# Semaphore waits that guard reuse of the three PSUM units in the fill and drain slots of the pipeline

A Trainium2 kernel in raw Bass, reviewed for correctness before it was run.

## The reference

~~~python
import numpy as np
import jax
import jax.numpy as jnp
def _softmax(x, axis=-1):
    return jax.nn.softmax(x, axis=axis)
def _gelu(x):
    return jax.nn.gelu(x, approximate=True)
def _silu(x):
    return jax.nn.silu(x)
def _sigmoid(x):
    return jax.nn.sigmoid(x)
def _layernorm(x, axis=-1, eps=1e-5):
    m = jnp.mean(x, axis=axis, keepdims=True)
    v = jnp.var(x, axis=axis, keepdims=True)
    return (x - m) / jnp.sqrt(v + eps)
def _scatter_add(tgt, idx, src, axis=0):
    return tgt.at[idx].add(src)
def _segment_sum(src, seg, n):
    return jax.ops.segment_sum(src, seg, n)
kernel_name = 'mk_conv_preact_d1_conv_nchw128_fff1d3'
def setup_inputs(seed: int = 0):
    np.random.seed(seed)
    _w = jnp.asarray
    def _rec_inputs():
        import jax
        import jax.numpy as jnp
        _gk = jax.random.key(seed)
        x = -0.0003972 + 0.9999 * jax.random.normal(jax.random.fold_in(_gk, 1), (64, 128, 64, 25), jnp.float32)
        return x
    x = _rec_inputs()
    def _L0_conv_setup():
        import jax, jax.numpy as jnp
        import numpy as np
        N_HEAD = 8
        key = jax.random.key(seed)
        ks = jax.random.split(key, 5)
        N, C, T, V = (64, 128, 64, 25)
        x = jax.random.normal(ks[0], (N, C, T, V), dtype=jnp.float32)
        Wa = jax.random.normal(ks[1], (C, C), dtype=jnp.float32) * (1.0 / np.sqrt(C))
        ba = jax.random.normal(ks[2], (C,), dtype=jnp.float32) * 0.01
        Wp = jax.random.normal(ks[3], (C, C), dtype=jnp.float32) * (1.0 / np.sqrt(C))
        bp = jax.random.normal(ks[4], (C,), dtype=jnp.float32) * 0.01
        temp = jnp.ones((N_HEAD, 1), dtype=jnp.float32)
        denom_bias = jnp.zeros((N_HEAD, 1, 1), dtype=jnp.float32)
        return {'x': x, 'Wa': Wa, 'ba': ba, 'Wp': Wp, 'bp': bp, 'temp': temp, 'denom_bias': denom_bias}
    _L0_conv_all = _L0_conv_setup()
    _L0_conv_in = {k: v for k, v in _L0_conv_all.items() if k in ('Wa', 'ba', 'Wp', 'bp', 'temp', 'denom_bias', )}
    del _L0_conv_all
    return {
        "x": x,
        "L0_conv_Wa": _L0_conv_in["Wa"],
        "L0_conv_ba": _L0_conv_in["ba"],
        "L0_conv_Wp": _L0_conv_in["Wp"],
        "L0_conv_bp": _L0_conv_in["bp"],
        "L0_conv_temp": _L0_conv_in["temp"],
        "L0_conv_denom_bias": _L0_conv_in["denom_bias"],
    }
def reference(x, L0_conv_Wa, L0_conv_ba, L0_conv_Wp, L0_conv_bp, L0_conv_temp, L0_conv_denom_bias):
    import jax
    import jax.numpy as jnp
    def _L0_conv_ref(x, Wa, ba, Wp, bp, temp, denom_bias):
        import jax, jax.numpy as jnp
        import numpy as np
        N_HEAD = 8
        N, C, T, V = x.shape
        H = N_HEAD
        hd = C // H
        res = x
        w = jnp.einsum('nctv,oc->notv', x, Wa) + ba[None, :, None, None]
        w = w.reshape(N, H, hd, T, V).transpose(0, 1, 3, 4, 2).reshape(N, H, T * V, hd)
        w_sq = w * w
        denom = jnp.maximum(jnp.cumsum(w_sq, axis=2), 1e-12)
        w_normed = w_sq / denom + denom_bias
        tmp = jnp.sum(w_normed, axis=-1) * temp
        Pi = jax.nn.softmax(tmp, axis=2)
        dots = jnp.cumsum(w_sq * Pi[..., None], axis=2) / (jnp.cumsum(Pi, axis=2) + 1e-08)[..., None]
        attn = 1.0 / (1.0 + dots)
        y = -(w * Pi[..., None]) * attn
        y = y.reshape(N, H, T, V, hd).transpose(0, 1, 4, 2, 3).reshape(N, C, T, V)
        y = jnp.einsum('nctv,oc->notv', y, Wp) + bp[None, :, None, None]
        y = y + res
        return jax.nn.relu(y)
    def _gn(v, G=32, eps=1e-5):
        B_, C_, H_, W_ = v.shape
        g = v.reshape(B_, G, C_ // G, H_, W_)
        m = jnp.mean(g, axis=(2, 3, 4), keepdims=True)
        s = jnp.var(g, axis=(2, 3, 4), keepdims=True)
        return ((g - m) / jnp.sqrt(s + eps)).reshape(v.shape)
    def _ln_c(v, eps=1e-6):
        m = jnp.mean(v, axis=1, keepdims=True)
        s = jnp.var(v, axis=1, keepdims=True)
        return (v - m) / jnp.sqrt(s + eps)
    def _ln_t(v, eps=1e-5):
        m = jnp.mean(v, axis=-1, keepdims=True)
        s = jnp.var(v, axis=-1, keepdims=True)
        return (v - m) / jnp.sqrt(s + eps)
    def _to_tokens(v):
        B_, C_, H_, W_ = v.shape
        return v.reshape(B_, C_, H_ * W_).transpose(0, 2, 1)
    def _from_tokens(t, like):
        B_, C_, H_, W_ = like.shape
        return t.transpose(0, 2, 1).reshape(B_, C_, H_, W_)
    x = x + _L0_conv_ref(_gn(x), L0_conv_Wa, L0_conv_ba, L0_conv_Wp, L0_conv_bp, L0_conv_temp, L0_conv_denom_bias)
    return x
_drawn_inputs = setup_inputs
def setup_inputs(seed=0):
    import zlib
    import numpy as np
    out = dict(_drawn_inputs(seed))
    spreads = {'L0_conv_temp': (1.0, 0.6), 'L0_conv_denom_bias': (0.0, 2.0)}
    factors = {'L0_conv_Wa': 25.622, 'L0_conv_ba': 200.0, 'L0_conv_Wp': 25.876, 'L0_conv_bp': 8.0}
    for name, (base, spread) in spreads.items():
        noise = np.random.default_rng([zlib.crc32(name.encode()), seed]).standard_normal(out[name].shape)
        drawn = base * np.exp(spread * noise) if base else spread * noise
        out[name] = jnp.asarray(drawn.astype(out[name].dtype))
    for name, factor in factors.items():
        out[name] = (out[name] * factor).astype(out[name].dtype)
    return out
~~~

## The kernel before

This version failed with a data race:

~~~text
PsumBankConflict: PSUM bank conflict (core 0): DVE READ(unit0) and the earlier PE WRITE(unit0) both use PSUM bank 0, partitions 0-31, and nothing orders them: the earlier instruction is PE instruction #3193 and engine DVE is only synchronized with PE instructions through #3188. Two engines may not access one 2048-byte PSUM bank within the same 32-partition quadrant at the same time, reads included and whether or not their bytes overlap (here partitions 0-127 on PE and 0-127 on DVE): the bank is one single-ported RAM per partition and the hardware does not arbitrate. On trn2 the NEFF runs to completion and NRT reports TRAINIUM_NC_ERROR_TYPE_PSUM_COLLISION (NRT_EXEC_COMPLETED_WITH_ERR, code 1004), a colliding read can return corrupted data and a colliding Activation or DVE write is mostly dropped; measured for every pairing of a PE write, an Activation read or write and a DVE read or write in one block, clean across quadrants and across banks. Order the two with a semaphore wait, or put them on different banks. (neuron-cc's scheduler fences such pairs, in a pass concourse does not run; Tile serializes the accesses to each PSUM bank.)
Prior Instruction I-1719 :  PE Matmult wait:S[residual_done]>=64 out=[dt.float32@unit0_set:[[1024, 128], [1, 512]]] in=[dt.float32@x7_set:[[1600, 128], [1, 512]], dt.float32@residual7_set:[[128, 128], [1, 128]]] start_tensor_calc=True stop_tensor_calc=False tile_size=(128, 128) tile_position=(0, 0) 
[cut]
~~~

~~~python
import concourse.bass as bass
from concourse import mybir
from contextlib import ExitStack
N, C, T, V = 64, 128, 64, 25
TV = T * V
HEADS, GROUPS = 8, 32
HD = C // HEADS
BATCH, QUARTERS, EIGHTHS, PARTS = 2, 4, 8, 3
Q, EI = TV // QUARTERS, TV // EIGHTHS
HALF = TV // 2
RING = 8
STAT, WIDE, HEAD, SOFT, SCAN, MULT, PROJ = 0, 1, 2, 4, 5, 6, 7
SLOTS = N + PROJ
GN_EPS, CUM_EPS, DENOM_MIN = 1e-5, 1e-8, 1e-12
FLOOR = 2.0 ** -64
LN_SCALE = 2.0 ** -32
MATRICES = ["ident", "group4", "mean_spread", "before", "same", "same_eps", "first_eps", "shift"]
BANK = 512
def pieces(lo, hi):
    out = []
    while lo < hi:
        end = min(hi, (lo // BANK + 1) * BANK)
        out.append((lo, end))
        lo = end
    return out
def conv_preact(nc, x, wa_t, wp_t, chan, rows, mats, sel, pick, group32, out):
    f32, bf16 = mybir.dt.float32, mybir.dt.bfloat16
    ALU, ACT, AX = mybir.AluOpType, mybir.ActivationFunctionType, mybir.AxisListType
    x_v = x.rearrange("n c t v -> n c (t v)")
    out_v = out.rearrange("n c t v -> n c (t v)")
    with ExitStack() as ctx:
        def sb(name, shape, dtype=f32):
            return ctx.enter_context(nc.sbuf_tensor(name, shape, dtype))
        def sem(name):
            return ctx.enter_context(nc.semaphore(name))
        xt = [sb(f"x{i}", [C, TV]) for i in range(RING)]
        wt = [sb(f"w{i}", [C, TV]) for i in range(RING)]
        wsq1 = [sb(f"wsq1_{i}", [C, TV]) for i in range(RING)]
        wsq = [sb(f"wsq{i}", [C, TV]) for i in range(2)]
        cum = [sb(f"cum{i}", [C, TV]) for i in range(2)]
        wa_sb, wp_sb = sb("wa", [C, C]), sb("wp", [C, C])
        wa_scaled = [sb(f"wa_scaled{i}", [C, C]) for i in range(2)]
        residual = [sb(f"residual{i}", [C, C]) for i in range(RING)]
        m_sb = sb("mats", [C, len(MATRICES), C])
        mat = {name: m_sb[:, i, :] for i, name in enumerate(MATRICES)}
        sel_f = sb("sel_f", [PARTS * 32, 2 * BATCH, C])
        sel_sb = sb("sel", [PARTS * 32, 2 * BATCH, C], bf16)
        pick_sb = sb("pick", [C, 2 * BATCH, 32])
        headw = sb("headw", [C, 2 * BATCH, 32])
        group_sb = sb("group32", [C, GROUPS])
        chan_sb = sb("chan", [C, 3])
        rows_sb = sb("rows", [C, 2 + EIGHTHS])
        c_row = sb("c_row", [C, 1])
        eps_gn = sb("eps_gn", [C, 1])
        gsum = sb("gsum", [C, RING])
        negm = sb("negm", [C, RING])
        ssq = sb("ssq", [C, RING])
        lvar = sb("lvar", [C, RING])
        rstd = sb("rstd", [C, RING])
        rstd1 = sb("rstd1", [C, RING])
        nmr = sb("nmr", [C, RING])
        bias_w = sb("bias_w", [C, RING])
        bias_o = sb("bias_o", [C, RING])
        E = sb("E", [C, EI])
        Ef = sb("Ef", [C, EI + 1])
        D = sb("D", [C, EI])
        spread_f = sb("spread_f", [C, 2, EI])
        rest = sb("rest", [C, 2, EI])
        parts = sb("parts", [C, PARTS, 2 * EI], bf16)
        stack = [sb(f"stack{i}", [PARTS * 32, QUARTERS, 2 * EI], bf16) for i in range(2)]
        rho, Nr = spread_f[:, 0, :], spread_f[:, 1, :]
        qmax, qmax8, rmax, ebias, esum = (sb("qmax", [C, 1]), sb("qmax8", [C, EIGHTHS]), sb("rmax", [C, 1]),
                                          sb("ebias", [C, 1]), sb("esum", [C, 1]))
        sums = sb("sums", [C, 2])
        nrs = sb("nrs", [C, 1])
        units = [ctx.enter_context(nc.psum_tensor(f"unit{i}", [C, 2 * BANK], f32)) for i in range(3)]
        head_ps = ctx.enter_context(nc.psum_tensor("head_ps", [C, BANK], f32))
        stat_ps = ctx.enter_context(nc.psum_tensor("stat_ps", [C, BANK], f32))
        N_UNITS, W_UNITS, O_UNITS, R_UNITS = (2, 0), (1, 2), (0, 1), (0, 1)
        consts_loaded, setup_dve = sem("consts_loaded"), sem("setup_dve")
        x_loaded = [sem(f"x_loaded{i}") for i in range(RING)]
        stored = [sem(f"stored{i}") for i in range(RING)]
        gsum_ps, gsum_done, mean_ps, negm_done = sem("gsum_ps"), sem("gsum_done"), sem("mean_ps"), sem("negm_done")
        ssq_done, var_ps, lvar_done, rstd_done = sem("ssq_done"), sem("var_ps"), sem("lvar_done"), sem("rstd_done")
        nmr_done, bias_o_done, bias_ps, bias_w_done = (sem("nmr_done"), sem("bias_o_done"), sem("bias_ps"),
                                                       sem("bias_w_done"))
        wa_scaled_done, rstd1_done, residual_done = sem("wa_scaled_done"), sem("rstd1_done"), sem("residual_done")
        w_ps, wsq_done, w_done = sem("w_ps"), sem("wsq_done"), sem("w_done")
        cum_done, clamp_done, lncum_done, rcum_done = (sem("cum_done"), sem("clamp_done"), sem("lncum_done"),
                                                       sem("rcum_done"))
        wsq1_done, ratio_done, head_done = sem("wsq1_done"), sem("ratio_done"), sem("head_done")
        qmax_done, qmax8_done, qmax_ps, rmax_done, ebias_done = (sem("qmax_done"), sem("qmax8_done"), sem("qmax_ps"),
                                                                 sem("rmax_done"), sem("ebias_done"))
        e_done, floor_done, sums_ps, sums_done, d_done = (sem("e_done"), sem("floor_done"), sem("sums_ps"),
                                                          sem("sums_done"), sem("d_done"))
        prev_done, nrs_done, neg_done, re_done, rho_done, q_done, n_done = (sem("prev_done"), sem("nrs_done"), sem("neg_done"), sem("re_done"),
                                                                  sem("rho_done"), sem("q_done"), sem("n_done"))
        hi_done, rest_done, mid_done, lo_done = sem("hi_done"), sem("rest_done"), sem("mid_done"), sem("lo_done")
        stacked = [sem("stacked0"), sem("stacked1")]
        pool_passed = sem("pool_passed")
        rho_ps, g_done, lng_done, rg_done = sem("rho_ps"), sem("g_done"), sem("lng_done"), sem("rg_done")
        n_ps, wn_done, y_done, o_ps, o_done = sem("n_ps"), sem("wn_done"), sem("y_done"), sem("o_ps"), sem("o_done")
        loads = [(wa_sb, wa_t), (wp_sb, wp_t), (m_sb, mats), (sel_f, sel), (pick_sb, pick), (group_sb, group32),
                 (chan_sb, chan), (rows_sb, rows)]
        SETUP = 16 * len(loads)
        def halves(h):
            return slice(h * HALF, (h + 1) * HALF)
        def run_slots(eng, slot, last_turn=N // RING):
            for k in range(RING):
                slot(k, 0, k, lambda lag, k=k: k - lag >= 0)
            with eng.Fori(1, last_turn) as turn:
                for u in range(RING):
                    slot(turn * RING + u, turn, u, lambda lag: True)
            for k in range(last_turn * RING, SLOTS):
                slot(k, k // RING, k % RING, lambda lag, k=k: k - lag < N)
        def batches(turn, u):
            return turn * (RING // BATCH) + ((u - SOFT) // BATCH + 1)
        def softmax_slot(u, there):
            return u % BATCH == 0 and there(SOFT)
        block = ctx.enter_context(nc.Block())
        @block.sync
        def _(sp):
            for t, src in loads:
                sp.dma_start(t[:], src).then_inc(consts_loaded, 16)
            for n in range(RING):
                sp.dma_start(xt[n][:, :], x_v[n, :, :]).then_inc(x_loaded[n], 16)
            def slot(k, turn, u, there):
                if there(PROJ):
                    up = (u - PROJ) % RING
                    sp.wait_ge(o_done, 2 * (k - PROJ) + 2)
                    sp.dma_start(out_v[k - PROJ, :, :], xt[up][:, :]).then_inc(stored[up], 16)
                    if not isinstance(k, int) or k + 1 < N:
                        sp.wait_ge(stored[up], 16 * (turn + (u - PROJ) // RING + 1))
                        sp.dma_start(xt[up][:, :], x_v[k + 1, :, :]).then_inc(x_loaded[up], 16)
                if softmax_slot(u, there):
                    b1 = batches(turn, u)
                    at = (u // BATCH) % 2
                    sp.wait_ge(lo_done, b1)
                    if there(PROJ):
                        sp.wait_ge(n_ps, 2 * (k - PROJ) + 2)
                    for p in range(PARTS):
                        for j in range(QUARTERS):
                            sp.dma_start(stack[at][32 * p:32 * p + 32, j, :],
                                         parts[32 * j:32 * j + 32, p, :]).then_inc(stacked[at], 16)
            run_slots(sp, slot, N // RING - 1)
            for u in range(RING):
                sp.wait_ge(stored[u], 16 * (N // RING))
        @block.tensor
        def _(pe):
            pe.wait_ge(consts_loaded, SETUP)
            pe.wait_ge(setup_dve, 4)
            def slot(k, turn, u, there):
                softmax = softmax_slot(u, there)
                b1 = batches(turn, u)
                def spread(lag, which, done_sem, unit_of, free):
                    s, at = (u - lag) % BATCH, ((u - lag + SOFT) // BATCH) % 2
                    rows_done = QUARTERS * PARTS * 16
                    pe.wait_ge(stacked[at], rows_done * (turn * (RING // BATCH // 2) + ((u - lag) // BATCH // 2 + 1)))
                    for h in range(2):
                        free(h)
                        for odd in range(2):
                            for j in (2 * h, 2 * h + 1):
                                start = (2 * (j % 2) + odd) * EI
                                for lo, hi in pieces(start, start + EI):
                                    src = which * EI + lo - start
                                    last = nc.tensor.matmul(units[unit_of[h]][:, lo:hi],
                                                            sel_sb[:, odd * BATCH + s, :],
                                                            stack[at][:, j, src:src + hi - lo], start=True,
                                                            stop=True, skip_group_check=True)
                        last.then_inc(done_sem, 1)
                def spread_n():
                    def free(h):
                        if h == 0 and there(HEAD):
                            pe.wait_ge(w_done, 2 * (k - HEAD) + 2)
                        if h == 1:
                            pe.wait_ge(g_done, 2 * (k - MULT) + 1)
                    spread(MULT, 1, n_ps, N_UNITS, free)
                def spread_rho():
                    def free(h):
                        if there(PROJ):
                            pe.wait_ge(o_done, 2 * (k - PROJ) + h + 1)
                    spread(SCAN, 0, rho_ps, R_UNITS, free)
                def wide():
                    pe.wait_ge(wa_scaled_done, k - WIDE + 1)
                    for h in range(2):
                        if there(MULT):
                            if h == 0:
                                pe.wait_ge(g_done, 2 * (k - MULT) + 2)
                            else:
                                pe.wait_ge(wn_done, 2 * (k - MULT) + 1)
                        for lo, hi in pieces(0, HALF):
                            last = nc.tensor.matmul(units[W_UNITS[h]][:, lo:hi], wa_scaled[(u - WIDE) % 2][:, :],
                                                    xt[(u - WIDE) % RING][:, h * HALF + lo:h * HALF + hi],
                                                    start=True, stop=True)
                        last.then_inc(w_ps, 1)
                def project(h):
                    up = (u - PROJ) % RING
                    if h == 0:
                        pe.wait_ge(residual_done, k - PROJ + 1)
                        if there(MULT):
                            pe.wait_ge(wn_done, 2 * (k - MULT) + 2)
                    elif there(WIDE):
                        pe.wait_ge(w_done, 2 * (k - WIDE) + 1)
                    cuts = pieces(0, HALF)
                    for lo, hi in cuts:
                        nc.tensor.matmul(units[O_UNITS[h]][:, lo:hi], residual[up][:, :],
                                         xt[up][:, h * HALF + lo:h * HALF + hi], start=True, stop=False)
                    if h == 0:
                        pe.wait_ge(y_done, k - PROJ + 1)
                    for lo, hi in cuts:
                        last = nc.tensor.matmul(units[O_UNITS[h]][:, lo:hi], wp_sb[:, :],
                                                wt[up][:, h * HALF + lo:h * HALF + hi], start=False, stop=True)
                    last.then_inc(o_ps, 1)
                def heads():
                    s = (u - HEAD) % BATCH
                    pe.wait_ge(ratio_done, k - HEAD + 1)
                    if s == 0 and there(SOFT):
                        pe.wait_ge(sums_done, b1)
                        pe.wait_ge(prev_done, b1)
                    for odd in range(2):
                        for j in range(QUARTERS):
                            at = (2 * j + odd) * EI
                            last = nc.tensor.matmul(head_ps[32 * j:32 * j + 32, 0:EI],
                                                    headw[:, odd * BATCH + s, :],
                                                    cum[(u - HEAD) % 2][:, at:at + EI],
                                                    start=(s == 0 and odd == 0), stop=(s == BATCH - 1 and odd == 1),
                                                    skip_group_check=True)
                    last.then_inc(head_done, 1)
                def row_max():
                    pe.wait_ge(qmax8_done, b1)
                    nc.tensor.matmul(head_ps[:, EI:EI + EIGHTHS], mat["same"], qmax8[:, :], start=True, stop=True,
                                     skip_group_check=True).then_inc(qmax_ps, 1)
                def row_sums():
                    pe.wait_ge(floor_done, b1)
                    col = head_ps[:, Q:Q + 1]
                    nc.tensor.matmul(col, mat["before"], esum[:, :], start=True, stop=False, skip_group_check=True)
                    nc.tensor.matmul(col, mat["same_eps"], esum[:, :], start=False, stop=True, skip_group_check=True)
                    nc.tensor.matmul(head_ps[:, Q + 1:Q + 2], mat["same"], esum[:, :], start=True, stop=True,
                                     skip_group_check=True)
                    col = head_ps[:, Q + 2:Q + 3]
                    nc.tensor.matmul(col, mat["shift"], Ef[:, EI:EI + 1], start=True, stop=False,
                                     skip_group_check=True)
                    nc.tensor.matmul(col, mat["first_eps"], esum[:, :], start=False, stop=True,
                                     skip_group_check=True).then_inc(sums_ps, 1)
                def group_sums():
                    pe.wait_ge(x_loaded[u], (turn + 1) * 16)
                    if there(STAT + 1):
                        pe.wait_ge(bias_w_done, k)
                    for j in range(QUARTERS):
                        last = nc.tensor.matmul(stat_ps[32 * j:32 * j + 32, 0:Q], group_sb[:, :],
                                                xt[u][:, j * Q:(j + 1) * Q], start=True, stop=True,
                                                skip_group_check=True)
                    last.then_inc(gsum_ps, 1)
                def group_mean():
                    pe.wait_ge(gsum_done, k + 1)
                    nc.tensor.matmul(stat_ps[:, Q:Q + 1], mat["mean_spread"], gsum[:, u:u + 1], start=True,
                                     stop=True, skip_group_check=True).then_inc(mean_ps, 1)
                def group_var():
                    pe.wait_ge(ssq_done, k + 1)
                    nc.tensor.matmul(stat_ps[:, Q + 1:Q + 2], mat["group4"], ssq[:, u:u + 1], start=True,
                                     stop=True, skip_group_check=True).then_inc(var_ps, 1)
                def bias():
                    pe.wait_ge(nmr_done, k + 1)
                    nc.tensor.matmul(stat_ps[:, Q + 2:Q + 3], wa_sb[:, :], nmr[:, u:u + 1], start=True, stop=True,
                                     skip_group_check=True).then_inc(bias_ps, 1)
                if there(MULT):
                    spread_n()
                if there(WIDE):
                    wide()
                if softmax:
                    row_max()
                if there(STAT):
                    group_sums()
                if there(PROJ):
                    project(0)
                if there(STAT):
                    group_mean()
                if softmax:
                    row_sums()
                if there(PROJ):
                    project(1)
                if there(STAT):
                    group_var()
                if there(HEAD):
                    heads()
                if there(SCAN):
                    spread_rho()
                if there(STAT):
                    bias()
            run_slots(pe, slot)
        @block.scalar
        def _(act):
            act.preload_act_table_set("natural_log_exp_and_others")
            act.wait_ge(setup_dve, 4)
            def slot(k, turn, u, there):
                b1 = batches(turn, u)
                m, um = k - WIDE, (u - WIDE) % RING
                c = cum[(u - WIDE) % 2]
                g = wsq1[(u - MULT) % RING]
                if there(MULT):
                    act.wait_ge(g_done, 2 * (k - MULT) + 2)
                    act.activation(g[:, :], g[:, :], ACT.Ln, scale=LN_SCALE).then_inc(lng_done, 1)
                    act.wait_ge(lng_done, k - MULT + 1)
                    act.activation(g[:, :], g[:, :], ACT.Exp, scale=-1.0).then_inc(rg_done, 1)
                if there(WIDE):
                    act.wait_ge(bias_w_done, m + 1)
                    if there(WIDE + 2):
                        act.wait_ge(ratio_done, m - 1)
                    if there(PROJ + 1):
                        act.wait_ge(o_ps, 2 * (k - PROJ - 1) + 2)
                    for h in range(2):
                        act.wait_ge(w_ps, 2 * m + h + 1)
                        ps = units[W_UNITS[h]][:, 0:HALF]
                        act.activation(wsq[um % 2][:, halves(h)], ps, ACT.Square,
                                       bias=bias_w[:, um:um + 1]).then_inc(wsq_done, 1)
                        act.activation(wt[um][:, halves(h)], ps, ACT.Identity,
                                       bias=bias_w[:, um:um + 1]).then_inc(w_done, 1)
                if softmax_slot(u, there):
                    act.wait_ge(ebias_done, b1)
                    act.activation(E[:, :], head_ps[:, 0:EI], ACT.Exp, bias=ebias[:, :],
                                   accum_out=esum[:, :]).then_inc(e_done, 1)
                if there(STAT):
                    act.wait_ge(negm_done, k + 1)
                    act.activation(wsq1[u][:, :], xt[u][:, :], ACT.Square, bias=negm[:, u:u + 1],
                                   accum_out=ssq[:, u:u + 1]).then_inc(ssq_done, 1)
                if there(WIDE):
                    act.wait_ge(clamp_done, m + 1)
                    act.activation(c[:, :], c[:, :], ACT.Ln).then_inc(lncum_done, 1)
                if there(STAT):
                    act.wait_ge(var_ps, k + 1)
                    act.activation(lvar[:, u:u + 1], stat_ps[:, Q + 1:Q + 2], ACT.Ln, bias=eps_gn[:, :],
                                   scale=1.0 / (C // GROUPS * TV)).then_inc(lvar_done, 1)
                    act.wait_ge(lvar_done, k + 1)
                    act.activation(rstd[:, u:u + 1], lvar[:, u:u + 1], ACT.Exp, scale=-0.5).then_inc(rstd_done, 1)
                if there(WIDE):
                    act.wait_ge(lncum_done, m + 1)
                    act.activation(c[:, :], c[:, :], ACT.Exp, scale=-1.0).then_inc(rcum_done, 1)
            run_slots(act, slot)
        @block.gpsimd
        def _(pool):
            pool.wait_ge(consts_loaded, SETUP)
            def slot(k, turn, u, there):
                b1 = batches(turn, u)
                if there(HEAD):
                    c, q = cum[(u - HEAD) % 2], wsq[(u - HEAD) % 2]
                    pool.wait_ge(rcum_done, k - HEAD + 1)
                    pool.tensor_tensor(c[:, :], c[:, :], q[:, :], ALU.mult).then_inc(ratio_done, 1)
                if there(MULT):
                    um = (u - MULT) % RING
                    pool.wait_ge(rg_done, k - MULT + 1)
                    pool.wait_ge(wn_done, 2 * (k - MULT) + 2)
                    pool.tensor_tensor(wt[um][:, :], wt[um][:, :], wsq1[um][:, :], ALU.mult).then_inc(y_done, 1)
                if there(WIDE):
                    um = (u - WIDE) % RING
                    pool.wait_ge(wsq_done, 2 * (k - WIDE) + 2)
                    pool.sem_inc(pool_passed, 1)
                    pool.tensor_scalar(wsq1[um][:, :], wsq[um % 2][:, :], 1.0, 1.0, ALU.add,
                                       ALU.mult).then_inc(wsq1_done, 1)
                if there(STAT):
                    pool.wait_ge(rstd_done, k + 1)
                    pool.sem_inc(pool_passed, 1)
                    pool.tensor_scalar(wa_scaled[u % 2][:, :], wa_sb[:, :], rstd[:, u:u + 1], 1.0, ALU.mult,
                                       ALU.mult).then_inc(wa_scaled_done, 1)
                    pool.tensor_scalar(rstd1[:, u:u + 1], rstd[:, u:u + 1], 1.0, 1.0, ALU.add,
                                       ALU.mult).then_inc(rstd1_done, 1)
                    pool.wait_ge(rstd1_done, k + 1)
                    pool.sem_inc(pool_passed, 1)
                    pool.tensor_scalar(residual[u][:, :], mat["ident"], rstd1[:, u:u + 1], 1.0, ALU.mult,
                                       ALU.mult).then_inc(residual_done, 1)
                if softmax_slot(u, there):
                    both = spread_f[:, :, :].rearrange("p a b -> p (a b)")
                    left = rest[:, :, :].rearrange("p a b -> p (a b)")
                    pool.wait_ge(hi_done, b1)
                    pool.tensor_tensor(left, both, parts[:, 0, :], ALU.subtract).then_inc(rest_done, 1)
                    pool.wait_ge(mid_done, b1)
                    pool.tensor_tensor(parts[:, 2, :], left, parts[:, 1, :], ALU.subtract).then_inc(lo_done, 1)
            run_slots(pool, slot)
        @block.vector
        def _(dve):
            dve.wait_ge(consts_loaded, SETUP)
            dve.memset(eps_gn[:, :], GN_EPS).then_inc(setup_dve, 1)
            dve.tensor_copy(sel_sb[:, :, :], sel_f[:, :, :]).then_inc(setup_dve, 1)
            dve.tensor_scalar(headw[:, :, :], pick_sb[:, :, :], chan_sb[:, 2:3], None, ALU.mult).then_inc(setup_dve, 1)
            dve.tensor_scalar(c_row[:, :], rows_sb[:, 1:2], float(HD), rows_sb[:, 0:1], ALU.mult,
                              ALU.mult).then_inc(setup_dve, 1)
            dve.wait_ge(setup_dve, 4)
            def slot(k, turn, u, there):
                softmax = softmax_slot(u, there)
                b1 = batches(turn, u)
                both = spread_f[:, :, :].rearrange("p a b -> p (a b)")
                left = rest[:, :, :].rearrange("p a b -> p (a b)")
                c = cum[(u - WIDE) % 2]
                def project(h):
                    up = (u - PROJ) % RING
                    dve.wait_ge(o_ps, 2 * (k - PROJ) + h + 1)
                    x_half = xt[up][:, halves(h)]
                    dve.scalar_tensor_tensor(out=x_half, in0=units[O_UNITS[h]][:, 0:HALF], scalar=bias_o[:, up:up + 1],
                                             in1=x_half, op0=ALU.add, op1=ALU.max).then_inc(o_done, 1)
                def times_n(h):
                    um = (u - MULT) % RING
                    dve.wait_ge(n_ps, 2 * (k - MULT) + h + 1)
                    dve.tensor_tensor(wt[um][:, halves(h)], units[N_UNITS[h]][:, 0:HALF], wt[um][:, halves(h)],
                                      ALU.mult).then_inc(wn_done, 1)
                def running_sum():
                    dve.wait_ge(wsq_done, 2 * (k - WIDE) + 2)
                    if there(WIDE + 2):
                        dve.wait_ge(head_done, k - WIDE - 1)
                    dve.tensor_tensor_scan(c[:, :], wsq[(u - WIDE) % 2][:, :], wsq[(u - WIDE) % 2][:, :], 0.0,
                                           ALU.add, ALU.bypass).then_inc(cum_done, 1)
                def clamp():
                    dve.wait_ge(cum_done, k - WIDE + 1)
                    dve.tensor_scalar(c[:, :], c[:, :], DENOM_MIN, None, ALU.max).then_inc(clamp_done, 1)
                def scan(h):
                    m, g = k - SCAN, wsq1[(u - SCAN) % RING]
                    if h == 0:
                        dve.wait_ge(wsq1_done, m + 1)
                    dve.wait_ge(rho_ps, 2 * m + h + 1)
                    if h:
                        dve.wait_ge(g_done, 2 * m + 1)
                    dve.tensor_tensor_scan(g[:, halves(h)], units[R_UNITS[h]][:, 0:HALF], g[:, halves(h)],
                                           g[:, HALF - 1:HALF] if h else 1.0, ALU.mult, ALU.add).then_inc(g_done, 1)
                def group_sum():
                    dve.wait_ge(gsum_ps, k + 1)
                    dve.reduce_sum(gsum[:, u:u + 1], stat_ps[:, 0:Q], axis=AX.X).then_inc(gsum_done, 1)
                def group_mean():
                    dve.wait_ge(mean_ps, k + 1)
                    dve.tensor_scalar(negm[:, u:u + 1], stat_ps[:, Q:Q + 1], -1.0 / (C // GROUPS * TV), None,
                                      ALU.mult).then_inc(negm_done, 1)
                def shifts():
                    dve.wait_ge(rstd_done, k + 1)
                    dve.tensor_tensor(nmr[:, u:u + 1], negm[:, u:u + 1], rstd[:, u:u + 1], ALU.mult).then_inc(nmr_done, 1)
                    dve.wait_ge(nmr_done, k + 1)
                    dve.tensor_tensor(bias_o[:, u:u + 1], nmr[:, u:u + 1], chan_sb[:, 1:2],
                                      ALU.add).then_inc(bias_o_done, 1)
                def bias_of_w():
                    dve.wait_ge(bias_ps, k + 1)
                    dve.tensor_tensor(bias_w[:, u:u + 1], stat_ps[:, Q + 2:Q + 3], chan_sb[:, 0:1],
                                      ALU.add).then_inc(bias_w_done, 1)
                def soft_max():
                    dve.wait_ge(head_done, b1 * BATCH)
                    dve.reduce_max(qmax[:, :], head_ps[:, 0:EI], axis=AX.X).then_inc(qmax_done, 1)
                    dve.wait_ge(qmax_done, b1)
                    dve.tensor_scalar(qmax8[:, :], rows_sb[:, 2:2 + EIGHTHS], qmax[:, :], None,
                                      ALU.mult).then_inc(qmax8_done, 1)
                def soft_bias():
                    dve.wait_ge(qmax_ps, b1)
                    dve.reduce_max(rmax[:, :], head_ps[:, EI:EI + EIGHTHS], axis=AX.X).then_inc(rmax_done, 1)
                    dve.wait_ge(rmax_done, b1)
                    dve.scalar_tensor_tensor(out=ebias[:, :], in0=rmax[:, :], scalar=c_row[:, :], in1=c_row[:, :],
                                             op0=ALU.add, op1=ALU.subtract, reverse1=True).then_inc(ebias_done, 1)
                def soft_floor():
                    dve.wait_ge(e_done, b1)
                    dve.tensor_scalar(Ef[:, 1:EI + 1], E[:, :], FLOOR, None, ALU.max).then_inc(floor_done, 1)
                def soft_reciprocal():
                    dve.wait_ge(floor_done, b1)
                    dve.reciprocal(rho, Ef[:, 1:EI + 1]).then_inc(re_done, 1)
                    dve.tensor_scalar(Nr, E[:, :], 1.0 / FLOOR, 1.0, ALU.mult, ALU.min).then_inc(q_done, 1)
                def soft_sums():
                    dve.wait_ge(sums_ps, b1)
                    dve.tensor_copy(sums[:, :], head_ps[:, Q:Q + 2]).then_inc(sums_done, 1)
                    dve.tensor_copy(Ef[:, 0:1], head_ps[:, Q + 2:Q + 3]).then_inc(prev_done, 1)
                    dve.wait_ge(sums_done, b1)
                    dve.reciprocal(nrs[:, :], sums[:, 1:2]).then_inc(nrs_done, 1)
                    dve.tensor_tensor_scan(D[:, :], E[:, :], E[:, :], sums[:, 0:1], ALU.add,
                                           ALU.bypass).then_inc(d_done, 1)
                    dve.wait_ge(nrs_done, b1)
                    dve.tensor_scalar(nrs[:, :], nrs[:, :], -LN_SCALE, None, ALU.mult).then_inc(neg_done, 1)
                    dve.wait_ge(prev_done, b1)
                    dve.wait_ge(re_done, b1)
                    dve.tensor_tensor(rho, Ef[:, 0:EI], rho, ALU.mult).then_inc(rho_done, 1)
                    dve.wait_ge(neg_done, b1)
                    dve.wait_ge(d_done, b1)
                    dve.wait_ge(q_done, b1)
                    dve.scalar_tensor_tensor(out=Nr, in0=Nr, scalar=nrs[:, :], in1=D[:, :], op0=ALU.mult,
                                             op1=ALU.mult).then_inc(n_done, 1)
                def soft_hi():
                    dve.wait_ge(rho_done, b1)
                    dve.wait_ge(n_done, b1)
                    if there(SOFT + BATCH):
                        wait_parts(turn, u)
                    dve.tensor_copy(parts[:, 0, :], both).then_inc(hi_done, 1)
                def soft_mid():
                    dve.wait_ge(rest_done, b1)
                    dve.tensor_copy(parts[:, 1, :], left).then_inc(mid_done, 1)
                def wait_parts(turn, u):
                    last = (u // BATCH - 1) % 2
                    n = turn * (RING // BATCH // 2) + ((u - SOFT - BATCH) // BATCH // 2 + 1)
                    dve.wait_ge(stacked[last], QUARTERS * PARTS * 16 * n)
                if softmax:
                    soft_max()
                if there(MULT):
                    times_n(0)
                    times_n(1)
                if there(PROJ):
                    project(0)
                if softmax:
                    soft_bias()
                if there(STAT):
                    group_sum()
                if there(WIDE):
                    running_sum()
                if there(STAT):
                    group_mean()
                if there(WIDE):
                    clamp()
                if softmax:
                    soft_floor()
                    soft_reciprocal()
                if there(PROJ):
                    project(1)
                if softmax:
                    soft_sums()
                    soft_hi()
                if there(STAT):
                    shifts()
                if there(SCAN):
                    scan(0)
                if softmax:
                    soft_mid()
                if there(SCAN):
                    scan(1)
                if there(STAT):
                    bias_of_w()
            run_slots(dve, slot)
def kernel(**inputs):
    import numpy as np
    import concourse.bacc as bacc
    from concourse.bass_utils import run_bass_kernel_spmd
    f = np.float32
    c = np.arange(C)
    eighth, sample, head = c // (HEADS * BATCH), c // HEADS % BATCH, c % HEADS
    same = (sample[:, None] == sample) & (head[:, None] == head)
    made = {
        "ident": c[:, None] == c,
        "group4": c[:, None] // 4 == c // 4,
        "mean_spread": c[:, None] % 32 == c // 4,
        "before": same & (eighth[:, None] < eighth),
        "same": same,
        "same_eps": same * CUM_EPS,
        "first_eps": (same & (eighth[None, :] == 0)) * CUM_EPS,
        "shift": c[:, None] + HEADS * BATCH == c,
    }
    mats = np.stack([made[n].astype(f) for n in MATRICES], axis=1)
    r = np.arange(32)
    sel = np.zeros((PARTS * 32, 2 * BATCH, C), f)
    pick = np.zeros((C, 2 * BATCH, 32), f)
    for odd in range(2):
        for s in range(BATCH):
            mine = (r // (HEADS * BATCH) == odd) & (r // HEADS % BATCH == s)
            row_of = mine & (r % HEADS == c[:, None] // HD)
            pick[:, odd * BATCH + s, :] = row_of
            sel[:, odd * BATCH + s, :] = np.tile(row_of.T, (PARTS, 1))
    group32 = (c[:, None] // 4 == np.arange(GROUPS)).astype(f)
    temp = np.asarray(inputs["L0_conv_temp"]).reshape(HEADS)
    denom_bias = np.asarray(inputs["L0_conv_denom_bias"]).reshape(HEADS)
    chan = np.stack([np.asarray(inputs["L0_conv_ba"]), np.asarray(inputs["L0_conv_bp"]), np.repeat(temp, HD)], axis=1)
    rows = np.concatenate([np.tile(temp, C // HEADS)[:, None], np.tile(denom_bias, C // HEADS)[:, None],
                           (eighth[:, None] == np.arange(EIGHTHS)).astype(f)], axis=1)
    arrays = {
        "x": np.asarray(inputs["x"]),
        "wa_t": np.ascontiguousarray(np.asarray(inputs["L0_conv_Wa"]).T),
        "wp_t": np.ascontiguousarray(np.asarray(inputs["L0_conv_Wp"]).T),
        "chan": np.ascontiguousarray(chan), "rows": np.ascontiguousarray(rows), "mats": np.ascontiguousarray(mats),
        "sel": sel, "pick": pick, "group32": group32,
    }
    nc = bacc.Bacc("TRN2", target_bir_lowering=False, num_devices=1)
    args = [nc.dram_tensor(f"in_{n}", a.shape, mybir.dt.from_np(a.dtype), kind="ExternalInput").ap() for n, a in arrays.items()]
    args.append(nc.dram_tensor("out", (N, C, T, V), mybir.dt.float32, kind="ExternalOutput").ap())
    conv_preact(nc, *args)
    r = run_bass_kernel_spmd(nc, [{f"in_{n}": a for n, a in arrays.items()}], core_ids=[0])
    return r.results[0]["out"]
~~~

## The change

The kernel pipelines 64 samples through stages at fixed slot lags. It shares three two-bank PSUM units among the w matmul, the rho spread, the N spread and the output projection. In steady state each PE write waits for the previous reader of its unit, but in fill and drain slots that reader belongs to another stage, because some stages are absent. The change adds alternative branches in `spread_n`, `spread_rho`, `wide` and `project`, so that each write waits for whichever read really came last in those slots. The body of the dynamic loop stays as it was.

~~~diff
--- before.py
+++ after.py
@@ -171,15 +171,21 @@
                 def spread_n():
                     def free(h):
                         if h == 0 and there(HEAD):
                             pe.wait_ge(w_done, 2 * (k - HEAD) + 2)
+                        elif h == 0 and there(PROJ):
+                            pe.wait_ge(wn_done, 2 * (k - PROJ) + 1)
                         if h == 1:
                             pe.wait_ge(g_done, 2 * (k - MULT) + 1)
                     spread(MULT, 1, n_ps, N_UNITS, free)
                 def spread_rho():
                     def free(h):
                         if there(PROJ):
                             pe.wait_ge(o_done, 2 * (k - PROJ) + h + 1)
+                        elif h == 1:
+                            pe.wait_ge(w_done, 2 * (k - WIDE) + 1)
+                        elif there(MULT):
+                            pe.wait_ge(wn_done, 2 * (k - MULT) + 2)
                     spread(SCAN, 0, rho_ps, R_UNITS, free)
                 def wide():
                     pe.wait_ge(wa_scaled_done, k - WIDE + 1)
                     for h in range(2):
@@ -187,8 +193,10 @@
                             if h == 0:
                                 pe.wait_ge(g_done, 2 * (k - MULT) + 2)
                             else:
                                 pe.wait_ge(wn_done, 2 * (k - MULT) + 1)
+                        elif there(HEAD):
+                            pe.wait_ge(w_done, 2 * (k - HEAD) + h + 1)
                         for lo, hi in pieces(0, HALF):
                             last = nc.tensor.matmul(units[W_UNITS[h]][:, lo:hi], wa_scaled[(u - WIDE) % 2][:, :],
                                                     xt[(u - WIDE) % RING][:, h * HALF + lo:h * HALF + hi],
                                                     start=True, stop=True)
@@ -198,10 +206,16 @@
                     if h == 0:
                         pe.wait_ge(residual_done, k - PROJ + 1)
                         if there(MULT):
                             pe.wait_ge(wn_done, 2 * (k - MULT) + 2)
+                        else:
+                            pe.wait_ge(o_done, 2 * (k - PROJ - 1) + 1)
                     elif there(WIDE):
                         pe.wait_ge(w_done, 2 * (k - WIDE) + 1)
+                    elif there(MULT):
+                        pe.wait_ge(g_done, 2 * (k - MULT) + 2)
+                    else:
+                        pe.wait_ge(o_done, 2 * (k - PROJ - 1) + 2)
                     cuts = pieces(0, HALF)
                     for lo, hi in cuts:
                         nc.tensor.matmul(units[O_UNITS[h]][:, lo:hi], residual[up][:, :],
                                          xt[up][:, h * HALF + lo:h * HALF + hi], start=True, stop=False)
~~~

## The check

The check is the build for the chip, then a run in the instruction-level simulator with its race detector on. The run must end, and the outputs must be finite and agree with the reference within bounds. The ways it can end:

A. it passes
B. a data race: two accesses to the same memory (SBUF, PSUM or DRAM) that nothing orders, a PSUM bank conflict among them
C. a semaphore race: a wait that different increments can meet, or an increment or clear that is not ordered with a wait and can change what the wait sees
D. deadlock or hang: instructions wait on each other for ever, whether the build finds the cycle, the simulator stops, or the run times out
E. NaN or inf turns up in an output or on the way
F. wrong values: finite, but they differ from the reference by more than the check allows
G. a read of memory that was never written or still holds another tile's data, or an access out of bounds
H. the build refuses the kernel: no space, an operand or instruction that the hardware rules do not allow, or a check of the builder such as low-precision accumulation
I. the chip stops the program with an error

## The review, before the run

**The old fault.** `residual_done>=64` identifies slot k=70, `project(0)` of sample 63. There `there(MULT)` is 70-6=64, which is not below 64, so no wait guarded unit0. The last reader of unit0 was DVE `project(0)` of slot 69, sample 62. That read raises `o_done` to 2*62+1=125. The new `pe.wait_ge(o_done, 2 * (k - PROJ - 1) + 1)` asks for 125, which is exact.

**unit0 (N h=1, O h=0, rho h=0).**
- N at slots 6..69 follows rho of slot k-1, and `g_done` 2(k-6)+1 is that read.
- `project(0)` at 7..69 follows N of the same slot and waits for `wn_done` 2(k-6)+2. Slot 70 is covered above.
- rho at slot 5 is the first use. At slot 6 it follows N h=1, and the new branch waits `wn_done`>=2. From slot 7 it waits for `o_done`.

**unit1 (W h=0, O h=1, rho h=1).**
- `wide` at slots 2..5 follows the previous `wide`; the new wait is `w_done` 2(k-2)+1. From slot 6 it follows rho of slot k-1, with `g_done` 2(k-6)+2.
- `project(1)` up to slot 64 follows `wide` of its own slot.
- At slots 65..69 it follows rho of slot k-1, sample k-6. The new `g_done` 2(k-6)+2 reaches 128 at slot 69, which is the final total.
- At slot 70 it follows `project(1)` of slot 69, with `o_done`>=126.
- rho at slots 5 and 6 follows `wide`, `w_done` 2(k-1)+1; afterwards it follows `o_done`.

**unit2 (N h=0, W h=1).**
- N up to slot 65 follows `wide` of slot k-1, and `w_done` 2(k-2)+2 is at most 128.
- At slots 66..69 it follows N of slot k-1, and the new `wn_done` 2(k-7)+1 is that read.
- `wide` at 2..5 waits for the previous ACT read, then for `wn_done`.

ACT reads each W unit twice, and `w_done` is on the second read.

**Deadlock.** Each new wait names work that does not need the waiting PE instruction.
- PE `wide` at slot 5 needs `w_done` 7 and 8 from ACT slot 4. ACT slot 4 needs `bias_w_done` 4, `ratio_done` 2 and the slot-4 `w_ps`, all produced earlier.
- PE rho at slot 5 needs `w_done` 9 from ACT slot 5. That needs `bias_w_done` 5 from DVE slot 4 and `ratio_done` 3 from Pool slot 4.
- PE rho at slot 6 needs `w_done` 11. ACT first waits for `g_done` 2, which comes from rho of slot 5.
- The drain waits name DVE work of slot k-1 only.

In the loop every `there` is true, so no new branch is emitted there.

**Semaphores.** `w_done` is raised only by ACT; `wn_done`, `g_done` and `o_done` only by DVE, in order. No count is ambiguous.

**head_ps and stat_ps.** These are unchanged. `row_max` waits `qmax8_done`, and `row_sums` waits `floor_done`, which follows ACT's read. The first `heads` of a batch waits `sums_done` and `prev_done`. The stat chain is gsum, negm, ssq, lvar, nmr, bias_w. The Trainium skill's PSUM page says a starting matmul clears written bits, not data, for its bank and quadrants. With BATCH=2, `heads` accumulates over an even slot and the next odd slot, with no other start in that bank between them.

**Tail.** Each x buffer gets eight stores, matching `16 * (N // RING)`. Stores wait for `o_done` 2n+2.

**Values.** The earlier run stopped before comparison, so this deserves the least trust. The recurrence g = rho*g + 1 + w², started at 1 with rho0 = 1e-8*S/E0, gives (1+dots)*D/E. N carries -D/S*2^-32, and the inverse g carries 2^32. E0 is the row maximum, so sums stay positive; the 2^-64 floor keeps the reciprocal and Ln arguments finite. Three bf16 parts hold about 24 bits. `max(psum + bias_o, x)` equals x + relu(...). The index maps of `sel`, `pick`, `shift` and `before` agree.

Chances: A 89%, B 3%, C 1%, D 2%, E 1%, F 3%, G 0.5%, H 0.3%, I 0.2%.

Forecast: A

## The result

The version passed the check.

## Why

**What the earlier run decides.** The failing matmul waited `S[residual_done]>=64` and read `residual7`. `project(0)` waits `residual_done, k - PROJ + 1`, so k is 70 and the sample is 63.

The instruction numbers agree. HALF is 800, so `pieces(0, HALF)` gives two cuts and each `project` issues four matmuls. If #3188 ends `project(0)` of slot 69, then #3189 to #3192 are `project(1)` of slot 69. No other PE stage runs before `project(0)` of slot 70, so #3193 is its first matmul. The conflicting DVE read is the one released by #3188: `project(0)` of sample 62.

**Slot 70, h=0.** At k=70, `there(MULT)` is 64 < 64, which is false, so the old code had no wait on unit0's last reader. The change adds `pe.wait_ge(o_done, 2 * (k - PROJ - 1) + 1)`, which is 125. DVE raises `o_done` twice per sample, in order, so 125 is exactly that read. Dropping the `- 1` would give 127, the read of the output this very matmul starts, and PE would wait for ever (not run).

**Slot 70, h=1.** Unit1 was last read by DVE `project(1)` of sample 62. Inside `project(0)` PE waits `y_done` 64, which rests on `wn_done` 128. DVE reaches that count in slot 69 before its `project` calls, so it does not cover the read. The new `o_done` target of 126 does. The earlier run stopped before this place, so the need for this wait is read from the code only.

**The other new branches.** By reading, they name reads that other waits already ordered:
- `wide` at slots 2 to 5: `wa_scaled_done` follows `rstd_done` of slot k-1, which ACT issues after that slot's w reads.
- `spread_rho` at slots 5 and 6: PE has passed `ssq_done` in `group_var`. ACT issues that square after its w reads. The negm it needs comes after DVE's `times_n`.
- `spread_n` at slots 66 to 69: `project(0)` of slot k-1 already waited `wn_done` 2(k-7)+2.
- `project(1)` at slots 65 to 69: `project(0)` of the same slot waited `wn_done` 2(k-6)+2, and DVE raises that after `scan(1)` of slot k-1.

This fits the earlier run, which stopped at slot 70 and reported none of these places. It also explains why the gap lay at the end: slot 70 has no STAT, MULT or SCAN stage to lend an ordering.

**No new hang.** Every new target is within the totals of 128 that `w_done`, `wn_done`, `g_done` and `o_done` reach, and names work that PE had already fed. A target one sample higher in `g_done, 2 * (k - MULT) + 2` would ask for 122 in `project(1)` at slot 65, which needs the rho spread that PE issues later in that slot, and never be met (not run).

**Numbers.** The earlier run gave no comparison. This pass shows the outputs are finite and within bounds, so the scaled recurrence, the floor and the three bf16 parts together stay within the check's bounds for these inputs in the simulator.

**Not settled.** The earlier run shows that unit0 needed a wait at slot 70. Whether the other new wait at slot 70, `o_done` 126, is strictly needed rests on reading.

## On a chip

The Trainium skill's page "PSUM — Partial Sum Buffer" says a chip neither arbitrates nor stalls two engines on one bank and quadrant, so the order of the accesses rests on the kernel's semaphore waits, old and new; no chip run is shown. The page "ScalarE: Activation LUTs" gives a measured error of up to 165 ULP for `Exp`; nothing shown here measures the chained `Ln` and `Exp` steps on a chip.

## The review in hindsight

The forecast was right. The deciding step was to identify the old failure as slot 70 from `residual_done>=64`, then count `o_done` for sample 62 and find that 125 is "exact". It then named a last reader for each of the three units at every fill and drain slot, which closed the bank conflicts, and checked the new waits for cycles.

One gap is real but harmless. The review treats each new branch as the guard of its read and does not ask which reads were ordered already. By reading, only the two `o_done` waits at slot 70 lack an older chain. For instance, `project(0)` of slot k-1 already waited for a higher `wn_done` than the new `spread_n` branch asks. Counting #3188 to #3193 would also have supported the slot from a second side.

## What to carry to other kernels

When several pipeline stages share a PSUM buffer, list for every fill and drain slot which stage read it last. A wait guarded by another stage's presence disappears when that stage ends, as it did here at slot 70. For a wait added there, check that its target is no lower than the last reader's count, stays within the semaphore's final total, and does not name work that needs the waiting instruction or anything its engine issues after it. A conflict report stops at the first place, so look for the same gap in the next write as well.
